# A change to a kernel

A Trainium2 kernel in raw Bass. Each change is traced through the code before it is run; then its result is given, and at the end why.

## The inputs

From the reference program:

~~~python
kernel_name = 'mk_macaron_d1_jaxref_r8_2928b3'
~~~

The reference program's inputs, by name, type and shape:

~~~text
L0_attn_hidden_states: float32 [8, 256, 128]
L0_attn_Wq: float32 [128, 128]
L0_attn_Wk: float32 [128, 128]
L0_attn_Wv: float32 [128, 128]
L0_attn_conv_q: float32 [128, 4]
L0_attn_conv_k: float32 [128, 4]
L0_attn_conv_v: float32 [128, 4]
L0_attn_Wb: float32 [128, 4]
L0_attn_fir_s: float32 [128, 3]
L0_attn_fir_m: float32 [128, 15]
L0_attn_fir_l: float32 [128, 64]
L0_attn_gW1: float32 [2688, 256]
L0_attn_gb1: float32 [256]
L0_attn_gW2: float32 [256, 20]
L0_attn_gb2: float32 [20]
L0_attn_log_tau: float32 [4]
L0_attn_eps_logit: float32 [4, 5]
L0_attn_norm_w: float32 [32]
L0_attn_Wo: float32 [128, 128]
L0_ffn_w1_w: float32 [512, 128]
L0_ffn_w1_s: float32 [512]
L0_ffn_w2_w: float32 [512, 128]
L0_ffn_w2_s: float32 [512]
L0_ffn_h1_w: float32 [512, 512]
L0_ffn_h1_s: float32 [512]
L0_ffn_h2_w: float32 [512, 512]
L0_ffn_h2_s: float32 [512]
L0_ffn_w3_w: float32 [128, 512]
L0_ffn_w3_s: float32 [128]
~~~

## The kernel

This version passes the check below. Parts that the changes do not touch are left out, as marked.

~~~python
from contextlib import ExitStack
import concourse.bass as bass
from concourse import mybir
ALU = mybir.AluOpType
ACT = mybir.ActivationFunctionType
AX_X = mybir.AxisListType.X
F32 = mybir.dt.float32
F32R = mybir.dt.float32r
B, L, D, H, P = 8, 256, 128, 4, 5
DH = D // H
HID = 512
KT = HID // 128
TILE = 512
NT = B * L // TILE
NCH = L // DH
TAPS = 4
NW = 2 * TAPS + 2
PAD = 4
HIST, WIN = 64, 96
LN_EPS, L2_EPS, RMS_EPS = 1e-5, 1e-6, 1e-5
HB, G = DH // 2, 2
NRING = 4
SPLIT = (4, 13)
def sums(q):
    return [(k, 2, q) for k in ("r1", "r2", "r3")]
def ffn_steps(f):
    last = f == 1
    s = [] if last else [("in", f, 0), ("in", f, 1), ("scan", f, 0)]
    s += [("mean", f, 0), ("mean", f, 1)]
    s += [("turn3", 2, 1), ("sq", 2, 9)] + sums(9) + [("turn", 2, 1)] if last else [("flag", f, 0), ("scan", f, 1)]
    s += [("var", f, 0), ("var", f, 1)]
    for a in range(0, NT, 2):
        b = a + 1
        more = a + 2 < NT
        if more and not last:
            s += [("up", f, a), ("flag", f, 1), ("up", f, b), ("in", f, a + 2), ("in", f, b + 2)]
        elif more:
            s += [("gate", 2, 2), ("gate", 2, 3), ("up", f, a), ("logit", 2, 2), ("logit", 2, 3), ("up", f, b)]
        else:
            s += [("up", f, a)] + ([("down", f, 1)] if last else []) + [("up", f, b)]
        if more and last:
            s += [("hid1", f, a), ("hid1", f, b), ("hid2", f, a), ("wo", 2, 2), ("wo", 2, 3), ("hid2", f, b), ("down", f, a),
                  ("mean", f, 2), ("mean", f, 3), ("var", f, 2), ("var", f, 3)]
        elif more:
            s += [("scan", f, 2), ("hid1", f, a), ("mean", f, a + 2), ("mean", f, b + 2), ("flag", f, 2), ("hid1", f, b),
                  ("var", f, a + 2), ("var", f, b + 2), ("hid2", f, a), ("hid2", f, b)]
        elif last:
            s += [("out", f, 0), ("out", f, 1), ("hid1", f, a), ("hid1", f, b), ("hid2", f, a), ("hid2", f, b)]
        else:
            s += [("hid1", f, a), ("mean", 2, 0), ("mean", 2, 1), ("gsum", f, 1), ("hid1", f, b),
                  ("var", 2, 0), ("var", 2, 1), ("hid2", f, a), ("hid2", f, b)]
        s += [] if more and last else [("down", f, a), ("down", f, b)]
        s += [("gsum", f, 0)] if more and not last else []
        s += [("out", f, a), ("out", f, b)] if last and not more else []
    return s
FIR_ORDER = (0, 1, 4, 5, 8, 9, 12, 13, 10, 11, 14, 15, 2, 3, 6, 7)
def att_steps():
    s = [("vproj", 2, 0)]
    for t in range(2):
        s += [("qkv", 2, t), ("vproj", 2, t + 1), ("mean", 2, t + 2), ("window", 2, 2 * t), ("window", 2, 2 * t + 1),
              ("var", 2, t + 2), ("sumsq", 2, t)]
    s += [("qkv", 2, 2), ("vproj", 2, 3), ("window", 2, 4), ("window", 2, 5), ("sumsq", 2, 2), ("qkv", 2, 3), ("gram", 2, 0), ("lmat", 2, 0),
          ("window", 2, 6), ("window", 2, 7), ("solve", 2, 0), ("sumsq", 2, 3)]
    fir = [("fir", 2, i) for i in FIR_ORDER]
    s += fir[0:4] + [("solve", 2, 1), ("gram", 2, 1), ("lmat", 2, 1), ("solve", 2, 2), ("xt", 2, 0)]
    s += [("token", 2, i) for i in (0, 1, 4, 5, 8, 9, 2, 3, 6, 7, 10, 11)]
    s += [("window", 2, i) for i in range(8, 16)] + fir[4:10]
    s += [("yy", 2, k) for k in range(4)] + [fir[10], ("turn4", 2, 0), ("turn4", 2, 1), ("sq", 2, 0), ("sq", 2, 1)] + sums(0)
    s += [("aq", 2, 0), ("r1", 2, 1), ("aq", 2, 1), ("r2", 2, 1), ("aq", 2, 2), ("r3", 2, 1), ("aq", 2, 3), ("sq", 2, 2),
          fir[11], ("bo", 2, 0), ("bo", 2, 1), ("sq", 2, 3), ("bo", 2, 2), ("bo", 2, 3)] + sums(2) + [("r1", 2, 3), ("first", 2, 0)]
    beside = {1: [fir[12], ("r2", 2, 3)], 2: [fir[13], ("r3", 2, 3), ("sq", 2, 4)], 3: [fir[14], ("r1", 2, 4)],
              4: [fir[15], ("numbers", 2, 0)], 5: [("r2", 2, 4)], 6: [("r3", 2, 4)], 7: []}
    for n in range(1, NCH):
        s += [("rec", 2, n)] + beside[n]
    s += [("turn3", 2, 0), ("sq", 2, 5), ("xt", 2, 1)] + [("yy", 2, k) for k in range(4, 8)] + sums(5) + [("turn", 2, 0)]
    s += [("sq", 2, 6), ("sq", 2, 7), ("aq", 2, 4), ("aq", 2, 5), ("gate", 2, 0), ("gate", 2, 1)] + sums(6) + sums(7)
    s += [("aq", 2, 6), ("aq", 2, 7), ("sq", 2, 8), ("logit", 2, 0), ("logit", 2, 1), ("r1", 2, 8), ("r2", 2, 8)]
    half = [None] + [("rec", 2, NCH + n) for n in range(1, NCH)]
    s += [("bo", 2, 4), ("bo", 2, 5), ("lturn", 2, 0), ("soft", 2, 0), ("bo", 2, 6), ("bo", 2, 7), ("r3", 2, 8), ("prob", 2, 0)]
    s += [("mul", 2, 0), ("first", 2, 1), half[1], ("addmix", 2, 0), ("mul", 2, 1), half[2], ("add", 2, 1), ("osq", 2, 1)]
    s += [half[3], ("rms", 2, 0), ("round", 2, 0), half[4], ("scale", 2, 0), half[5], ("wo", 2, 0), half[6], ("wo", 2, 1), half[7]]
    return s
STEPS = ffn_steps(0) + att_steps() + ffn_steps(1)
RING_A = {"in": 1, "flag": 1, "gsum": 1, "up": KT, "hid1": KT, "hid2": KT, "out": 1, "qkv": 3, "window": 1, "token": 1, "fir": 1,
          "yy": 1, "bo": 1, "gate": 2, "logit": 1, "addmix": 1}
RING_D = {"vproj": 1, "mean": 1, "var": 1, "up": KT, "down": 1, "sumsq": 2, "gram": H, "aq": 1, "rec": 1,
          "wo": 1}
def ring_of(step):
    kind, _, i = step
    return RING_A.get(kind, 0), RING_D.get(kind, 0)
def before(kinds, weight=lambda s: 1):
    out, n = {}, 0
    for s in STEPS:
        out[s] = n
        if s[0] in kinds:
            n += weight(s)
    return out, n
ANY = {s[0] for s in STEPS}
A_AT, _ = before(ANY, lambda s: ring_of(s)[0])
D_AT, _ = before(ANY, lambda s: ring_of(s)[1])
LAYERS = ("up", "hid1", "hid2")
SET_AT, _ = before(LAYERS)
USED_AT, _ = before(("hid1", "hid2", "down"))
USERS = [s for s in STEPS if s[0] in ("hid1", "hid2", "down")]
NORM_AT, _ = before(("mean",))
VAR_AT, _ = before(("var",))
UP_AT, _ = before(("up",))
STATS = ((4, 0), (0, 0), (1, 0), (2, 0), (4, 1), (3, 0), (0, 1), (1, 1), (2, 1), (3, 1))
LAST_STAT = (5, 9)
FILL = {("up", 1, 4): [("lturn", 1), ("soft", 1)], ("hid1", 0, 0): [("tanh", 1)], ("hid1", 0, 1): [("prob", 1)],
        ("hid1", 0, 2): [("mul", 2)], ("hid1", 0, 3): [("mul", 3)], ("hid1", 1, 0): [("add", 2)],
        ("hid1", 1, 3): [("add", 3)], ("hid2", 0, 0): [("osq", 2), ("rms", 1), ("scale", 1)], ("hid2", 0, 1): [("osq", 3)],
        ("hid2", 0, 3): [("wo", 2), ("wo", 3)]}
ACT_FILL, DVE_FILL = ("tanh", "osq"), ("lturn", "soft", "prob", "mul", "add", "rms", "scale", "wo")
NEXT_LN = [(k, 1, i) for k in ("mean", "var") for i in (2, 3)]
INNER = {("down", 1, 0), *NEXT_LN}
MAGIC = 0x5F3759DF
V = dict(s1=0, s2=4, g1=8, g2=12, s3=16, norm=17, ltau=18, gb2=19, gb1=20, epsl=22,
         atau=28, gbt=28, etau=29, eeps=30, lntau=35, s3h=36, itau=37, eps=38, rest=43, l2eps=44, lneps=45, rmseps=46,
         mtau=47, rt0=55, epsd=48, vtap=56)
NVEC = 27
ARENA = 38912
AO = dict(vacc0=5120, vacc1=8192, qs=0, ny=8960, kn=16384, vb=18432, kq=20480, ln=30208, vpad=34816,
          vk=0, bo=0, yu=4096, lmat0=32768, tinv0=33792, lmat1=6144, tinv1=7168, ssb=22016, alt=8192, vt0=24576, vt1=16384, aq1=19968, xt=14336, paths=24576,
          sq=36864, st=34816, stt=4096, hid=6144, hid0=16384, lg=18432, pl=4096, small=12288,
          osq=23552, oc=36864)
def program(nc, d, out):
    ctx = ExitStack()
    with ctx:
        def sb(name, shape, dt=F32, c=ctx):
            return c.enter_context(nc.sbuf_tensor(name, shape, dt))
        def sem(name):
            return ctx.enter_context(nc.semaphore(name))
        ps_a = [ctx.enter_context(nc.psum_tensor(f"ps_a{i}", [128, 512], F32)) for i in range(NRING)]
        ps_d = ctx.enter_context(nc.psum_tensor("ps_d", [128, NRING, 512], F32))
        x_t = sb("x_t", [128, B * L])
        ident = sb("ident", [128, 128])
# ... lines 138 to 179 left out
        fin = sb("fin", [128, 2, TILE], F32, c3)
# ... lines 181 to 185 left out
        def at(name, *shape):
            n = 1
            for s in shape:
                n *= s
            v = arena[:, AO[name]:AO[name] + n]
            if len(shape) == 1:
                return v
            names = "abcdef"[:len(shape)]
            return v.rearrange(f"p ({' '.join(names)}) -> p {' '.join(names)}", **dict(zip(names, shape)))
        def ln_bufs(f):
            if f == 1:
                v = at("paths", G, P, 2, TILE)
                return {k: v[:, 1, 1 + i] for i, k in enumerate(("xc", "sq", "y", "u"))}
            v = {0: ln_0, 2: at("ln", 8, TILE)}[f]
            return {k: v[:, 2 * i:2 * i + 2, :] for i, k in enumerate(("xc", "sq", "y", "u"))}
        gbuf = [ghbuf[:, 0:4], gbuf_1]
        hbuf = [ghbuf[:, 4:6], hbuf_1]
        store = [iobuf_1[:, i] for i in range(3)] + [wst_1[:, 5632:6144].rearrange("p (j c) -> p j c", j=4)]
# ... lines 204 to 215 left out
               at("aq1", 4, NCH, 2, DH))
        lmat, tinv = ([at(f"{name}{g}", DH, DH) for g in range(G)] for name in ("lmat", "tinv"))
        tmp_d, tmp_p = (at("xt", G, DH * DH)[:, g, 0:256] for g in range(G))
        pall = at("paths", G, P, DH, DH)[:, ::-1].rearrange("p g a t c -> p a g t c")
        paths = [pall[:, p] for p in range(P)]
        st = at("st", G, DH, 32)
        st_t = at("stt", B * L)
        hid = [at("hid0", 2, 2, TILE), at("hid", 2, 2, TILE)]
        pl = [at("pl", DH, 32), at("osq", DH, 32)]
        o_sq = at("osq", DH, DH)
        o_c = at("oc", 2 * TILE)
        sm = at("small", 1536)
        qs = at("qs", 10, TILE)
        vacc = [at(f"vacc{k}", 2, L) for k in range(2)]
        sq_p = at("sq", 2, DH, DH)
        lg = [at("lg", 2 * TILE), at("paths", G, P, 2 * TILE)[:, 1, 0]]
        names = ("ld_x ld_x2 ld_up ld_hid ld_vec ld_proj ld_gate ld_late ld_w2 ld_t0 ld_t1 st_out "
                 "consts eps_set mask_done ld_h1 low_seen up_round h1_round hid_round w2_round conv_round vec_act "
                 "pe_a act_a pe_d dve_d dve_lo act_hi act_sq act_t dve_xn xn_pad pad_zero "
                 "act_v act_ss act_nt dve_nrm pool_beta eye_done l_turned pool_inv inv_done path4 state act_l nums summed act_osq "
                 "st_zero act_stat dve_stat act_norm path3 st_turned ld_h2 act_exp dve_sub mixed dve_ms act_rms "
                 "o_turned dve_step act_step pool_step").split()
        S = {n: sem(n) for n in names}
        x_dram = d["x"].rearrange("(a j p) c -> a p j c", j=4, p=128)
        out_dram = out.rearrange("(a j p) c -> a p j c", j=4, p=128)
        tflat = toep[:, :, :, :, :].rearrange("p a h d x -> p (a h d x)")
        taps = tflat[:, 0:1024]
        proj = tflat[:, 1536:2048].rearrange("p (i n) -> p i n", i=4)
        conv_s = tflat[:, 2048:2048 + NW * 128].rearrange("p (i n) -> p i n", i=NW)
        gx_s = tflat[:, 3712:3968]
        mtmp = tflat[:, 3968:4224].rearrange("p (a b) -> p a b", a=2)
        lnb = {f: ln_bufs(f) for f in range(3)}
        ex5 = sm[:, 0:320].rearrange("p (a t c) -> p a t c", a=2, c=P)
        pr5 = sm[:, 320:640].rearrange("p (a t c) -> p a t c", a=2, c=P)
        mx, su = sm[:, 640:672], sm[:, 672:704]
        ms, var, rt, t2 = (sm[:, 704 + 32 * k:736 + 32 * k] for k in range(4))
        den = sm[:, 832:992].rearrange("p (t c) -> p t c", c=P)
        ny = at("ny", 4, TILE)
        def low_halves(lo, hi):
            return w_in[0][:, lo:hi].bitcast(mybir.dt.int16).rearrange("p (n x) -> p n x", x=2)[:, :, 0]
        def vc(name, i=0, n=1):
            return vec[:, V[name] + i:V[name] + i + n]
        def tile(ap, t):
            return ap[:, t * TILE:(t + 1) * TILE]
        def tile2(ap, g):
            return ap[:, 2 * g * TILE:2 * (g + 1) * TILE]
        def chunked(ap, t):
            g, o = t // 2, 64 * (t % 2)
            return ap[:, NCH * g:NCH * g + NCH, o:o + 64].rearrange("p n (b t) -> p b n t", b=2)
        def plain(ap):
            return ap.rearrange("p (b n t) -> p b n t", b=2, n=NCH)
        def x_ready(e, f, t):
            if f == 0:
                e.wait_ge(S["act_a"], A_AT[("in", 0, t)] + 1)
            elif f == 2:
                e.wait_ge(S["dve_d"], D_AT[("down", 0, t)] + 1)
            else:
                e.wait_ge(S["dve_d"], D_AT[("wo", 2, t)] + 1)
        def part_entry(e, f):
            if f == 2:
                e.wait_ge(S["dve_d"], D_AT[("down", 0, NT - 1)] + 1)
                e.wait_ge(S["act_a"], A_AT[("gsum", 0, 1)] + 1)
                e.wait_ge(S["conv_round"], 1)
        def set_free(e, j):
            if j >= 3:
                user = USERS[j - 3]
                if user[0] == "down":
                    e.wait_ge(S["pe_d"], D_AT[user] + 1)
                else:
                    e.wait_ge(S["pe_a"], A_AT[user] + KT)
        ENTRY = {("vproj", 2, 0): 2}
        def load_weights(e, stage, first, second, rest):
            e.dma_start(stage[:, 0:512], d["w1"]).then_inc(first, 16)
            e.dma_start(stage[:, 512:1024], d["w2"]).then_inc(first, 16)
            for k, o in (("h1", 1024), ("h2", 3072)):
                e.dma_start(stage[:, o:o + 2048].rearrange("p (k n) -> p k n", k=KT),
                            d[k].rearrange("(k p) n -> p k n", p=128)).then_inc(second if k == "h1" else rest, 16)
            e.dma_start(stage[:, 5120:5632].rearrange("p (k n) -> p k n", k=KT),
                        d["w3"].rearrange("(k p) n -> p k n", p=128)).then_inc(rest, 16)
        def load_toep(e, grp):
            for h in range(H):
                rows = bass.AP(d["fir"].tensor, d["fir"].offset + (4 * h + grp) * 384 * 8, [[24, WIN], [8, WIN], [1, 8]])
                e.dma_start(toep[0:WIN, grp % 2, h], rows).then_inc(S[f"ld_t{grp % 2}"], 16)
        blk = ctx.enter_context(nc.Block())
        @blk.sync
        def _(e):
            for a in range(2):
                e.dma_start(iobuf_0[:, a], x_dram[a]).then_inc(S["ld_x"], 16)
            load_weights(e, w_in[0], S["ld_up"], S["ld_h1"], S["ld_hid"])
            for a in range(2, NT):
                e.dma_start(iobuf_0[:, a], x_dram[a]).then_inc(S["ld_x2"], 16)
            e.dma_start(proj, d["proj"].rearrange("p (i n) -> p i n", i=4)).then_inc(S["ld_proj"], 16)
            e.dma_start(taps, d["taps"].to_broadcast([128, 1024])).then_inc(S["ld_proj"], 16)
            e.dma_start(gx_s, d["gW1"][0:D, :]).then_inc(S["ld_proj"], 16)
            e.dma_start(gate_2[:, :, :], d["gW2"].rearrange("(k p) n -> p k n", p=128)).then_inc(S["ld_late"], 16)
            e.dma_start(wo_w[:, :], d["Wo"]).then_inc(S["ld_late"], 16)
            for pair in range(2):
                if pair:
                    e.wait_ge(S["pe_a"], A_AT[("gsum", 0, 0)] + 1)
                for h2 in range(2):
                    r = D + 128 * (2 * pair + h2)
                    src = bass.AP(d["gW1"].tensor, d["gW1"].offset + r * 2 * D,
                                  [[2 * D, 128], [HID * 2 * D, P], [1, 2 * D]])
                    e.dma_start(g_rows[:, h2], src).then_inc(S["ld_gate"], 16)
            e.wait_ge(S["conv_round"], 1)
            e.wait_ge(S["mask_done"], 1)
            load_toep(e, 0)
            load_toep(e, 1)
            e.wait_ge(S["pe_d"], D_AT[("gram", 2, 1)] + H)
            for grp, last_use in ((2, 1), (3, 5), (0, 11), (1, 15)):
                e.wait_ge(S["pe_a"], A_AT[("fir", 2, last_use)] + 1)
                load_toep(e, grp)
            e.wait_ge(S["pe_a"], A_AT[("logit", 2, 1)] + 1)
            load_weights(e, w_in[1], S["ld_w2"], S["ld_h2"], S["ld_h2"])
            for t in range(NT):
                e.wait_ge(S["act_a"], A_AT[("out", 1, t)] + 1)
                e.dma_start(out_dram[t], store[t]).then_inc(S["st_out"], 16)
            e.wait_ge(S["st_out"], 16 * NT)
        @blk.gpsimd
        def _(e):
            step = [0]
            def own(ins):
                step[0] += 1
                ins.then_inc(S["pool_step"], 1)
                e.wait_ge(S["pool_step"], step[0])
            own(e.memset(vc("lneps"), LN_EPS))
            e.memset(vc("rt0"), 0.0).then_inc(S["eps_set"], 1)
            own(e.memset(ident[:, :], 0.0))
            own(e.memset(mean_w[:, :], 1.0 / D))
            own(e.memset(vc("l2eps"), L2_EPS))
            own(e.memset(vc("rmseps"), RMS_EPS))
            own(e.affine_select(out=ident[:, :], in_=ident[:, :], compare_op=ALU.not_equal, fill=1.0,
                                base=0, pattern=[[-1, 128]], channel_multiplier=1))
            e.tensor_tensor(cent_w[:, :], ident[:, :], mean_w[:, :], ALU.subtract).then_inc(S["consts"], 1)
            own(e.memset(head_w[:, :], 0.0))
            own(e.memset(pick[:, :], 0.0))
            own(e.memset(mtmp, 1.0))
            for q in range(4):
                own(e.memset(head_w[32 * q:32 * q + 32, 32 * q:32 * q + 32], 1.0))
# ... lines 355 to 361 left out
            e.tensor_scalar(pick[:, 16:19], pick[:, 16:19], 1.0 / DH, None, ALU.mult).then_inc(S["mask_done"], 1)
            e.wait_ge(S["pe_a"], A_AT[("up", 0, NT - 1)] + KT)
            e.wait_ge(S["pe_d"], D_AT[("up", 0, NT - 1)] + KT)
            own(e.memset(xnp[:, 0, :, 0:PAD].bitcast(F32), 0.0))
            e.memset(xnp[:, 1, :, 0:PAD].bitcast(F32), 0.0).then_inc(S["xn_pad"], 1)
# ... lines 367 to 369 left out
            for t in range(NT):
                beta = qs[:, 4 + t % 2]
                e.wait_ge(S["act_a"], A_AT[("qkv", 2, t)] + 3)
                own(e.tensor_scalar(beta, beta, 0.5, 0.5, ALU.mult, ALU.add))
                e.wait_ge(S["act_v"], t + 1)
# ... lines 375 to 379 left out
                if t == 1:
                    e.wait_ge(S["dve_xn"], VAR_AT[("var", 2, NT - 1)] + 1)
                    own(e.memset(at("tinv0", DH * DH), 0.0))
                    e.memset(at("tinv0", DH * DH)[:, 0:DH * DH:DH + 1], 1.0).then_inc(S["eye_done"], 1)
# ... lines 384 to 396 left out
            e.wait_ge(S["path4"], G)
            e.wait_ge(S["pe_a"], A_AT[("window", 2, 15)] + 1)
            e.memset(st[:, :, :, 4 * P:32], 0.0).then_inc(S["st_zero"], 1)
        @blk.scalar
        def _(e):
            step = [0]
            def own(ins):
                step[0] += 1
                ins.then_inc(S["act_step"], 1)
            def settle():
                e.wait_ge(S["act_step"], step[0])
            e.dma_start(vec[:, 0:NVEC], d["vec"][:, 0:NVEC]).then_inc(S["ld_vec"], 16)
            e.dma_start(vc("vtap", 0, TAPS), d["vec"][:, NVEC:NVEC + TAPS]).then_inc(S["ld_vec"], 16)
            e.wait_ge(S["eps_set"], 1)
            own(e.activation(vc("rt0"), vc("lneps"), ACT.Abs_reciprocal_sqrt))
            def numbers():
                e.wait_ge(S["ld_vec"], 32)
                own(e.activation(vc("atau"), vc("ltau"), ACT.Abs))
                settle()
                own(e.activation(vc("etau"), vc("atau"), ACT.Exp, scale=-1.0))
                own(e.activation(vc("eeps", 0, P), vc("epsl", 0, P), ACT.Exp, scale=-1.0))
                settle()
                e.activation(vc("lntau"), vc("etau"), ACT.Ln, bias=1.0).then_inc(S["vec_act"], 1)
            def squares(q):
                p, g = STATS[q]
                if q >= 2:
                    e.wait_ge(S["dve_stat"], q - 1)
                if p == 4:
                    e.wait_ge(S["path4"], G)
                if p == 3:
                    e.wait_ge(S["path3"], g + 1)
                e.activation(sq_p[:, q % 2], paths[p][:, g], ACT.Square).then_inc(S["act_stat"], 1)
            def preload(table):
                settle()
                own(e.activation(vc("rt0"), vc("lneps"), table))
            def late(kind, i):
                if kind == "soft":
                    e.wait_ge(S["dve_sub"], 1)
                    e.activation(ex5[:, 0], ex5[:, 0], ACT.Exp).then_inc(S["act_exp"], 1)
                    preload(ACT.Abs_reciprocal_sqrt)
                elif kind == "tanh":
                    e.wait_ge(S["dve_sub"], 2)
                    e.activation(ex5[:, 1], ex5[:, 1], ACT.Tanh, scale=0.5).then_inc(S["act_exp"], 1)
                elif kind == "osq":
                    r = slice(HB * (i % 2), HB * (i % 2) + HB)
                    e.wait_ge(S["summed"], i if i else 1)
                    e.activation(o_sq[:, r], paths[0][:, i // 2, r], ACT.Square).then_inc(S["act_osq"], 1)
                elif kind == "rms":
                    e.wait_ge(S["dve_ms"], 1)
                    e.activation(rt, var, ACT.Abs_reciprocal_sqrt).then_inc(S["act_rms"], 1)
                    preload(ACT.Sqrt)
            def mean(s):
                kind, f, i = s
                n, dd = NORM_AT[s], D_AT[s]
                if n >= 2:
                    e.wait_ge(S["dve_xn"], n - 1)
                e.wait_ge(S["pe_d"], dd + 1)
                e.activation(lnb[f]["sq"][:, i % 2], ps_d[:, dd % NRING], ACT.Square).then_inc(S["act_sq"], 1)
            def var_(s):
                kind, f, i = s
                dd = D_AT[s]
                e.wait_ge(S["pe_d"], dd + 1)
                own(e.activation(lnb[f]["y"][:, i % 2], ps_d[:, dd % NRING], ACT.Abs_reciprocal_sqrt,
                                 bias=vc("lneps")))
                settle()
                e.activation(lnb[f]["sq"][:, i % 2], lnb[f]["y"][:, i % 2], ACT.Square, scale=0.5 ** 0.5).then_inc(S["act_t"], 1)
            def next_norm():
                for s in NEXT_LN[0:2]:
                    mean(s)
                preload(ACT.Abs_reciprocal_sqrt)
                for s in NEXT_LN[2:4]:
                    var_(s)
            for s in STEPS:
# ... lines 470 to 479 left out
                    e.activation(tile(x_t, i), bank[:, :], ACT.Copy).then_inc(S["act_a"], 1)
# ... lines 481 to 512 left out
                elif kind == "gram":
                    e.wait_ge(S["pool_beta"], NT * (i + 1) // 2)
                    for h in range(H):
                        e.wait_ge(S["pe_d"], dd + h + 1)
                        e.activation(alt[i][:, h, :, 0], ps_d[:, (dd + h) % NRING].rearrange(
                            "p (n a t) -> p n a t", n=NCH, a=2)[:, :, 0], ACT.Copy).then_inc(S["act_l"], 1)
                elif kind in ("hid1", "hid2"):
                    j = SET_AT[s]
                    set_free(e, j)
                    for m in range(KT):
                        gi = KT * j + m
                        sc = vc("g1" if kind == "hid1" else "g2", m)
                        e.wait_ge(S["pe_a"], a + m + 1)
                        e.wait_ge(S["dve_lo"], gi - 3)
                        src = ps_a[(a + m) % NRING]
                        e.activation(gbuf[f][:, gi % 4], src[:, :], ACT.Gelu, scale=sc).then_inc(S["act_step"], 1)
                        step[0] += 1
                        e.activation(acts[f][:, j % 3, 0, m], src[:, :], ACT.Gelu, scale=sc).then_inc(S["act_a"], 1)
# ... lines 531 to 537 left out
                elif kind == "qkv":
# ... lines 539 to 541 left out
                    else:
                        e.wait_ge(S["pad_zero"], 1)
                    e.wait_ge(S["dve_d"], D_AT[("vproj", 2, i)] + 1)
                    e.activation(vpad[:, 2 * i:2 * i + 2, HIST:HIST + L], vacc[k2], ACT.Silu).then_inc(S["act_v"], 1)
                    for w in range(3):
# ... lines 547 to 555 left out
                elif kind == "sumsq":
                    for w in range(2):
                        y = ny[:, 2 * w + i % 2]
                        e.wait_ge(S["pe_d"], dd + w + 1)
                        own(e.activation(y, ps_d[:, (dd + w) % NRING], ACT.Abs_reciprocal_sqrt, bias=vc("l2eps")))
                        settle()
# ... lines 562 to 584 left out
                elif kind == "bo":
                    e.wait_ge(S["pe_a"], a + 1)
                    e.activation(bo[:, i // 4, :, i % 4].rearrange("p n x c -> p n (x c)"),
                                 bank[:, :].rearrange("p (n c) -> p n c", n=NCH), ACT.Copy).then_inc(S["act_a"], 1)
                elif kind == "sq":
                    squares(i)
# ... lines 591 to 596 left out
                elif kind == "round":
                    e.wait_ge(S["ld_w2"], 32)
                    e.wait_ge(S["ld_h2"], 48)
                    e.activation(w_f[1][:, :], w_in[1][:, 0:5632], ACT.Copy).then_inc(S["w2_round"], 1)
                elif kind == "gate":
                    if i >= 2:
                        e.wait_ge(S["pe_a"], A_AT[("logit", 2, i - 2)] + 1)
                    for m in range(2):
                        e.wait_ge(S["pe_a"], a + m + 1)
                        e.activation(hid[i // 2][:, i % 2, m], ps_a[(a + m) % NRING][:, :], ACT.Gelu,
                                     bias=vc("gb1", m)).then_inc(S["act_a"], 1)
                    if i == 3:
                        preload(ACT.Silu)
                elif kind == "logit":
                    if i == 0:
                        e.wait_ge(S["nums"], 1)
                    if i == 2:
                        e.wait_ge(S["o_turned"], 1)
                    e.wait_ge(S["pe_a"], a + 1)
                    e.activation(tile(lg[i // 2], i % 2), bank[:, :], ACT.Identity, bias=vc("gbt"), scale=vc("itau")
                                 ).then_inc(S["act_a"], 1)
                    if i == 1:
                        preload(ACT.Exp)
                elif kind == "addmix":
                    e.wait_ge(S["pe_a"], a + 1)
                    src = bank[:, :].rearrange("p (t c) -> p t c", c=DH)
                    own(e.activation(paths[0][:, i, 0:HB], src, ACT.Copy))
                    e.activation(o_sq[:, 0:HB], src, ACT.Square).then_inc(S["act_a"], 1)
                elif kind in ("soft", "osq", "rms"):
                    late(kind, i)
                elif kind == "out":
                    e.wait_ge(S["pe_a"], a + 1)
                    e.activation(store[i], bank[:, :].rearrange("p (j c) -> p j c", j=4), ACT.Copy
                                 ).then_inc(S["act_a"], 1)
        @blk.tensor
        def _(e):
            def take_a(n):
                if n >= NRING:
                    e.wait_ge(S["act_a"], n - NRING + 1)
                return ps_a[n % NRING]
            def take_d(n):
                if n >= NRING:
                    e.wait_ge(S["dve_d"], n - NRING + 1)
                return ps_d[:, n % NRING]
            any_low = {}
            def if_low(which, layer, s):
                if which not in any_low:
                    n = ("up", "hid1", "hid2").index(which)
                    e.wait_ge(S["act_a"], A_AT[("flag", 0, n)] + 1)
                    any_low[which] = e.value_load(low_any[0:1, n:n + 1], min_val=0, max_val=2 ** 23)
                with e.If(any_low[which] > 0):
                    layer(s, True)
                with e.If(any_low[which] < 1):
                    layer(s, False)
            def products(bank, f, r, acts_hi, acts_lo, low, start, stop):
                hi, lo = (acts_hi.bitcast(F32), acts_lo.bitcast(F32)) if low else (acts_hi, acts_lo)
                w = w_in[f][:, r] if low else w_f[f][:, r]
                e.matmul(bank, w, hi, start=start, stop=False)
                return e.matmul(bank, w, lo, start=False, stop=stop)
            def up(s, low):
                kind, f, i = s
                x = xn_f[f][:, i % 2]
                e.wait_ge(S["dve_xn"], VAR_AT[("var", f, i)] + 1)
                for m in range(KT):
                    for bank, o, done in ((take_a(A_AT[s] + m)[:, :], 0, "pe_a"), (take_d(D_AT[s] + m), 512, "pe_d")):
                        r = slice(o + 128 * m, o + 128 * m + 128)
                        products(bank, f, r, x[:, 0], x[:, 1], low, True, True).then_inc(S[done], 1)
            def down(s, low):
                kind, f, i = s
                c, bank = USED_AT[s], take_d(D_AT[s])
                x = acts[f][:, c % 3]
                for k in range(KT):
                    e.wait_ge(S["dve_lo"], KT * c + k + 1)
                    r = slice(5120 + 128 * k, 5120 + 128 * k + 128)
                    last = products(bank, f, r, x[:, 0, k], x[:, 1, k], low, k == 0, k == KT - 1)
                last.then_inc(S["pe_d"], 1)
            def hidden(s, low):
                kind, f, i = s
                a, c = A_AT[s], USED_AT[s]
                o = 1024 if kind == "hid1" else 3072
                for m in range(KT):
                    bank = take_a(a + m)
                    for k in range(KT):
                        if m == 0:
                            e.wait_ge(S["dve_lo"], KT * c + k + 1)
                        r = slice(o + 512 * k + 128 * m, o + 512 * k + 128 * m + 128)
                        last = products(bank[:, :], f, r, acts[f][:, c % 3, 0, k], acts[f][:, c % 3, 1, k], low,
                                        k == 0, k == KT - 1)
                    last.then_inc(S["pe_a"], 1)
                    if s == ("hid2", 1, 1) and m == 2:
                        wo(2)
                        wo(3)
                        down(("down", 1, 0), low)
# ... lines 690 to 693 left out
            def mean(s):
                kind, f, i = s
                x_ready(e, f, i)
                e.matmul(take_d(D_AT[s]), cent_w[:, :], tile(x_t, i), start=True, stop=True).then_inc(S["pe_d"], 1)
            def var_(s):
                kind, f, i = s
                e.wait_ge(S["act_sq"], NORM_AT[("mean", f, i)] + 1)
                e.matmul(take_d(D_AT[s]), mean_w[:, :], lnb[f]["sq"][:, i % 2], start=True, stop=True).then_inc(S["pe_d"], 1)
            def wo(i):
                e.wait_ge(S["o_turned"], i // 2 + 1)
                e.matmul(take_d(D_AT[("wo", 2, i)]), wo_w[:, :], tile(o_c, i % 2), start=True, stop=True).then_inc(S["pe_d"], 1)
            def sumsq(i):
                for w in range(2):
                    e.wait_ge(S["act_ss"], 2 * i + w + 1)
                    e.matmul(take_d(D_AT[("sumsq", 2, i)] + w), head_w[:, :], qs[:, 6 + 2 * w + i % 2], start=True, stop=True
                             ).then_inc(S["pe_d"], 1)
            e.wait_ge(S["consts"], 1)
            for _ in range(5):
                e.matmul(take_a(0)[:, 0:128], cent_w[:, :], mean_w[:, :], start=True, stop=True)
            for s in STEPS:
# ... lines 714 to 759 left out
                elif kind == "vproj":
                    e.wait_ge(S["dve_xn"], VAR_AT[("var", 2, i)] + 1)
                    bank = take_d(dd).rearrange("p (b t) -> p b t", b=2)
                    for n, (hw, hx) in enumerate(((0, 0), (0, 1), (1, 0))):
                        last = e.matmul(bank, conv_w[:, hw, 2 * TAPS], xnp[:, hx, 2 * i:2 * i + 2, PAD:PAD + L],
                                        start=n == 0, stop=n == 2)
                    last.then_inc(S["pe_d"], 1)
                elif kind == "qkv":
                    if i == 0:
# ... lines 769 to 781 left out
                elif kind in ("window", "token"):
                    if s == ("token", 2, 0):
                        e.wait_ge(S["pool_beta"], NT)
                    if s == ("window", 2, 0):
                        e.wait_ge(S["pad_zero"], 1)
# ... lines 787 to 797 left out
                elif kind == "gram":
                    e.wait_ge(S["pool_beta"], NT * (i + 1) // 2)
                    for h in range(H):
                        bank = take_d(dd + h)
                        r = slice(32 * h, 32 * h + 32)
                        for n in range(NCH):
                            for b in range(4):
                                c = slice(32 * b, 32 * b + 32)
                                last = e.matmul(bank[c, 64 * n:64 * n + 64].rearrange("p (a t) -> p a t", a=2),
                                                kn[r, NCH * i + n, c], kq[r, :, NCH * i + n, c],
                                                start=True, stop=True)
                        last.then_inc(S["pe_d"], 1)
                elif kind == "fir":
                    grp, half = i // 4, i // 2 % 2
                    if i == FIR_ORDER[8 * half]:
                        e.wait_ge(S["act_a"], A_AT[("window", 2, 8 * half + 7)] + 1)
                    if i % 2 == 0:
                        e.wait_ge(S[f"ld_t{grp % 2}"], 64 * (3 - grp // 2 if half else 1 + grp // 2))
                    bank = take_a(a)
                    for c4 in range(4):
# ... lines 818 to 823 left out
                elif kind == "yy":
                    g, h = i // 4, i % 4
                    e.wait_ge(S["inv_done"], g + 1)
                    e.wait_ge(S["act_a"], A_AT[("token", 2, 11)] + 1)
                    bank = take_a(a)
                    for n in range(NCH):
# ... lines 830 to 834 left out
                elif kind in ("aq", "bo"):
                    g, b = i // 4, i % 4
                    e.wait_ge(S["act_a"], A_AT[("yy", 2, 4 * g + 3)] + 1)
                    bank, r = take_d(dd) if kind == "aq" else take_a(a), slice(32 * b, 32 * b + 32)
                    for n in range(1 if kind == "aq" else 0, NCH):
                        for h in range(H):
                            c, o = slice(32 * h, 32 * h + 32), DH if kind == "aq" else 0
                            last = e.matmul(bank[c, 64 * n:64 * n + 64], yu[r, g, h, n, o:o + DH],
                                            alt[g][r, h, n, 1:3].rearrange("p x c -> p (x c)"), start=True, stop=True)
                    last.then_inc(S["pe_d" if kind == "aq" else "pe_a"], 1)
                elif kind == "rec":
                    g, n = i // NCH, i % NCH
                    if n == 1:
                        e.wait_ge(S["dve_d"], D_AT[("aq", 2, 4 * g + 3)] + 1)
                    e.wait_ge(S["state"], (NCH - 1) * g + n)
                    bank = take_d(dd)
                    for b in range(4):
                        for h in range(H):
                            r = slice(32 * h, 32 * h + 32)
                            last = e.matmul(bank[r, 64 * b:64 * b + 64].rearrange("p (x t) -> p x t", x=2), s_sb[r, g, b],
                                            aqs[g][r, b, n], start=True, stop=True)
                    last.then_inc(S["pe_d"], 1)
                elif kind == "gate":
                    if i == 2:
# ... lines 859 to 862 left out
                    for m in range(2):
                        c = slice(128 * m, 128 * m + 128)
                        bank = take_a(a + m)[:, :]
                        for n, (hw, hx) in enumerate(((0, 0), (0, 1), (1, 0))):
                            e.matmul(bank.rearrange("p (b t) -> p b t", b=2), gate_x[:, hw, c],
                                     xnp[:, hx, 2 * i:2 * i + 2, PAD:PAD + L], start=n == 0, stop=False)
                        e.matmul(bank, gate_s[:, c], tile(st_t, i), start=False, stop=True).then_inc(S["pe_a"], 1)
                elif kind == "logit":
                    bank = take_a(a)[:, :]
                    if i == 0:
                        e.wait_ge(S["ld_late"], 32)
                    for m in range(2):
                        e.wait_ge(S["act_a"], A_AT[("gate", 2, i)] + m + 1)
                        last = e.matmul(bank, gate_2[:, m, :], hid[i // 2][:, i % 2, m], start=m == 0, stop=m == 1)
                    last.then_inc(S["pe_a"], 1)
                elif kind == "addmix":
                    e.wait_ge(S["mixed"], 1)
                    bank = take_a(a)[:, :].rearrange("p (t c) -> p t c", c=DH)
                    for p in range(P):
                        last = e.matmul(bank, ident[:, :], paths[p][:, i, 0:HB], start=p == 0, stop=p == P - 1)
                    last.then_inc(S["pe_a"], 1)
                elif kind == "wo" and i < 2:
                    wo(i)
                elif kind == "out":
                    e.wait_ge(S["dve_d"], D_AT[("down", 1, i)] + 1)
                    bank = take_a(a)
                    for j in range(4):
                        last = e.transpose(bank[:, 128 * j:128 * j + 128], fin[:, i % 2, 128 * j:128 * j + 128], ident[:, :])
                    last.then_inc(S["pe_a"], 1)
        @blk.vector
        def _(e):
            step = [0]
            def own(ins):
                step[0] += 1
                ins.then_inc(S["dve_step"], 1)
            def settle():
                e.wait_ge(S["dve_step"], step[0])
            def numbers():
                e.wait_ge(S["vec_act"], 1)
                own(e.tensor_scalar(vc("mtau"), vc("ltau"), 0.0, 0.5, ALU.max, ALU.add))
                own(e.tensor_scalar(vc("epsd", 0, P), vc("eeps", 0, P), 1.0, 5.0, ALU.add, ALU.mult))
                settle()
                own(e.tensor_tensor(vc("mtau"), vc("mtau"), vc("lntau"), ALU.add))
                own(e.reciprocal(vc("eps", 0, P), vc("epsd", 0, P)))
                settle()
                own(e.reciprocal(vc("itau"), vc("mtau")))
                own(e.tensor_reduce(vc("rest"), vc("eps", 0, P), AX_X, ALU.add))
                settle()
                own(e.tensor_scalar(vc("rest"), vc("rest"), -1.0, 1.0, ALU.mult, ALU.add))
                e.tensor_tensor(vc("gbt"), vc("gb2"), vc("itau"), ALU.mult).then_inc(S["nums"], 1)
            def projections():
# ... lines 914 to 927 left out
                own(e.tensor_scalar(wo_w[:, :], wo_w[:, :], vc("norm"), None, ALU.mult))
            def refine(bank, half_y2, y, centred, src, eps, out, shape, done, freed):
                own(e.scalar_tensor_tensor(out=half_y2, in0=bank, scalar=eps, in1=half_y2, op0=ALU.add, op1=ALU.mult))
                e.scalar_tensor_tensor(out=src, in0=centred, scalar=-1.0, in1=y, op0=ALU.mult, op1=ALU.mult
                                       ).then_inc(S["dve_d"], done)
                e.wait_ge(S["dve_d"], freed)
                settle()
                for o, h, v in zip(out, shape(half_y2), shape(src)):
                    own(e.scalar_tensor_tensor(out=o, in0=h, scalar=1.5, in1=v, op0=ALU.subtract, op1=ALU.mult))
            def newton(rounds):
                for _ in range(rounds):
                    own(e.tensor_tensor(t2, rt, rt, ALU.mult))
                    settle()
                    own(e.scalar_tensor_tensor(out=t2, in0=t2, scalar=-0.5, in1=var, op0=ALU.mult, op1=ALU.mult))
                    settle()
                    own(e.scalar_tensor_tensor(out=rt, in0=t2, scalar=1.5, in1=rt, op0=ALU.add, op1=ALU.mult))
                    settle()
            def late(kind, i):
                if kind == "wo":
                    dd = D_AT[("wo", 2, i)]
                    e.wait_ge(S["pe_d"], dd + 1)
                    e.tensor_tensor(tile(x_t, i), tile(x_t, i), ps_d[:, dd % NRING], ALU.add).then_inc(S["dve_d"], 1)
                elif kind == "lturn":
                    e.wait_ge(S["act_a"], A_AT[("logit", 2, 2 * i + 1)] + 1)
                    own(e.transpose(pl[i].rearrange("p t c -> p (t c)"),
                                    lg[i].rearrange("p (x t) -> p t x", t=DH)))
# ... lines 954 to 995 left out
                elif kind == "rms":
                    if i == 0:
                        e.wait_ge(S["act_a"], A_AT[("addmix", 2, 0)] + 1)
                    e.wait_ge(S["act_osq"], (1, 3)[i])
                    own(e.tensor_reduce(ms, o_sq, AX_X, ALU.add))
# ... lines 1001 to 1012 left out
                elif kind == "scale":
# ... lines 1014 to 1019 left out
                    if i:
                        e.wait_ge(S["pe_d"], D_AT[("wo", 2, 1)] + 1)
                    e.transpose(o_c.rearrange("p (x t) -> p t x", t=DH), paths[0][:, i].rearrange("p t c -> p (t c)")
                                ).then_inc(S["o_turned"], 1)
            def substitute(first, last):
                for j in range(first, last):
# ... lines 1026 to 1036 left out
            def var_(s):
# ... lines 1038 to 1041 left out
                dm = D_AT[("mean", f, i)]
                done = 2 if dd == dm + 1 else (1, 3)[i % 2]
                refine(ps_d[:, dd % NRING], b["sq"], b["y"], ps_d[:, dm % NRING], b["xc"], LN_EPS, (b["u"],),
                       lambda ap: (ap,), done, dm + 1 if done == 1 else dd + 1)
                settle()
                if s == ("var", 2, 0):
                    e.wait_ge(S["pe_a"], A_AT[("up", 0, NT - 1)] + KT)
                    e.wait_ge(S["pe_d"], D_AT[("up", 0, NT - 1)] + KT)
                if f == 2:
                    hi, lo = (xnp[:, part, 2 * i:2 * i + 2, PAD:PAD + L] for part in range(2))
                    u = b["u"].rearrange("p (b t) -> p b t", b=2)
                else:
                    if i >= 2:
                        e.wait_ge(S["pe_d"], D_AT[("up", f, i - 2)] + KT)
                    hi, lo, u = xn_f[f][:, i % 2, 0], xn_f[f][:, i % 2, 1], b["u"]
                own(e.tensor_copy(hi, u))
                settle()
                e.tensor_tensor(lo, u, hi.bitcast(F32), ALU.subtract).then_inc(S["dve_xn"], 1)
            def down(s):
                kind, f, i = s
                dd = D_AT[s]
                e.wait_ge(S["pe_d"], dd + 1)
                if f == 1 and i >= 2:
                    e.wait_ge(S["pe_a"], A_AT[("out", 1, i - 2)] + 1)
                e.scalar_tensor_tensor(out=fin[:, i % 2] if f == 1 else tile(x_t, i), in0=ps_d[:, dd % NRING],
                                       scalar=vc("s3h"), in1=tile(x_t, i), op0=ALU.mult, op1=ALU.add
                                       ).then_inc(S["dve_d"], 1)
            for s in STEPS:
                kind, f, i = s
                if s in INNER:
                    continue
                a, dd = A_AT[s], D_AT[s]
                if s in ENTRY:
                    part_entry(e, ENTRY[s])
                if kind == "mean":
                    pass
                elif kind == "var":
                    var_(s)
                elif kind == "up":
                    j = SET_AT[s]
                    set_free(e, j)
                    for m in range(KT + 1):
                        if m < KT:
                            e.wait_ge(S["pe_d"], dd + m + 1)
                            e.wait_ge(S["act_a"], a + m + 1)
                            if KT * j + m >= 2:
                                e.wait_ge(S["dve_lo"], KT * j + m - 1)
                            e.scalar_tensor_tensor(out=hbuf[f][:, m % 2], in0=ps_d[:, (dd + m) % NRING],
                                                   scalar=vc("s2", m), in1=gbuf[f][:, (KT * j + m) % 4],
                                                   op0=ALU.mult, op1=ALU.mult).then_inc(S["dve_d"], 1)
                        if m:
                            e.wait_ge(S["act_hi"], UP_AT[s] * KT + m)
                            e.tensor_tensor(acts[f][:, j % 3, 1, m - 1], hbuf[f][:, (m - 1) % 2],
                                            acts[f][:, j % 3, 0, m - 1].bitcast(F32), ALU.subtract
                                            ).then_inc(S["dve_lo"], 1)
                        for k, n in FILL.get((kind, i, m), ()) if f else ():
                            late(k, n)
                    if s == ("up", 0, 1):
                        own(e.tensor_scalar(vc("s3h"), vc("s3"), 0.5, None, ALU.mult))
# ... lines 1101 to 1109 left out
                elif kind in ("hid1", "hid2"):
                    j = SET_AT[s]
                    for m in range(KT):
                        e.wait_ge(S["act_a"], a + m + 1)
                        e.tensor_tensor(acts[f][:, j % 3, 1, m], gbuf[f][:, (KT * j + m) % 4],
                                        acts[f][:, j % 3, 0, m].bitcast(F32), ALU.subtract).then_inc(S["dve_lo"], 1)
                        for k, n in FILL.get((kind, i, m), ()) if f else ():
                            if k in DVE_FILL:
# ... lines 1118 to 1126 left out
                elif kind == "vproj":
                    acc, z = vacc[i % 2], ps_d[:, dd % NRING].rearrange("p (b t) -> p b t", b=2)
                    e.wait_ge(S["pe_d"], dd + 1)
                    if i >= 2:
                        e.wait_ge(S["act_v"], i - 1)
                    own(e.tensor_scalar(acc, z, vc("vtap", TAPS - 1), None, ALU.mult))
                    for back in range(1, TAPS):
# ... lines 1134 to 1138 left out
                        else:
                            tap.then_inc(S["dve_d"], 1)
                elif kind == "sumsq":
                    k2 = i % 2
                    e.wait_ge(S["act_a"], A_AT[("qkv", 2, i)] + 3)
                    for w in range(2):
                        src, t, y = qs[:, 2 * w + k2], qs[:, 6 + 2 * w + k2], ny[:, 2 * w + k2]
# ... lines 1146 to 1151 left out
                elif kind == "gram":
                    mk = mask[:, 1].unsqueeze(1).to_broadcast([128, NCH, DH])
                    for h in range(H):
                        e.wait_ge(S["act_l"], H * i + h + 1)
                        e.tensor_tensor(alt[i][:, h, :, 1], ps_d[:, (dd + h) % NRING].rearrange(
                            "p (n a t) -> p n a t", n=NCH, a=2)[:, :, 1], mk, ALU.mult).then_inc(S["dve_d"], 1)
                elif kind == "lmat":
                    turned = e.transpose(lmat[i].rearrange("p i j -> p (i j)"),
# ... lines 1160 to 1233 left out
_OUT = (B * L, D)
def lay_out(x):
    import numpy as np
    def cols(name):
        return np.asarray(x[name]).reshape(-1, 128).T
# ... lines 1239 to 1247 left out
    vec = [cols("L0_ffn_w1_s"), cols("L0_ffn_w2_s"), cols("L0_ffn_h1_s"), cols("L0_ffn_h2_s"), cols("L0_ffn_w3_s"),
           np.tile(a["L0_attn_norm_w"], H)[:, None], np.repeat(a["L0_attn_log_tau"], DH)[:, None],
# ... lines 1250 to 1261 left out
def kernel(**inputs):
    import concourse.bacc as bacc
    from concourse.bass_utils import run_bass_kernel_spmd
    nc = bacc.Bacc("TRN2", target_bir_lowering=False, num_devices=1)
    arrays = lay_out(inputs)
    d = {k: nc.dram_tensor("in_" + k, v.shape, mybir.dt.from_np(v.dtype), kind="ExternalInput").ap() for k, v in arrays.items()}
    out = nc.dram_tensor("y", _OUT, F32, kind="ExternalOutput").ap()
    program(nc, d, out)
    r = run_bass_kernel_spmd(nc, [{"in_" + k: v for k, v in arrays.items()}], core_ids=[0])
    return r.results[0]["y"].reshape(B, L, D)
~~~

## The check

Each version is built for the chip and then run in the instruction-level simulator with its race detector on. The run must end, and the outputs must be finite and agree with the reference within bounds. A version can fail by a data race, a semaphore race, a deadlock, NaN or inf, wrong values, a read of memory that it has not written, or a refusal by the build. The simulator fills memory that was never written with NaN and refuses most reads of bytes that still belong to an earlier tile. The race detector takes semaphore waits and drains, with what follows from them, as order. Queue order serves between TensorE's matmuls and transposes, except in the row-tile case below; on another engine it does not order a compute instruction's write after an earlier compute instruction's read, whatever the distance. It also counts as data races, when nothing orders them, two engines on one PSUM bank and 32-partition quadrant, reads included; two matmuls from different row tiles of one tiling mode into one bank and quadrant; and two Pool instructions in which different Q7 cores both read or both write the same 16 partitions, the cores being counted from each operand's start partition. A wait on an engine's compute instruction covers its earlier compute instructions. Most reads of SBUF or PSUM bytes last written under another tensor's name are refused, padding included.

## Change 1, to the kernel above

~~~diff
--- before.py
+++ after.py
@@ -81,12 +81,15 @@
     s += [half[3], ("rms", 2, 0), ("round", 2, 0), half[4], ("scale", 2, 0), half[5], ("wo", 2, 0), half[6], ("wo", 2, 1), half[7]]
     return s
 STEPS = ffn_steps(0) + att_steps() + ffn_steps(1)
+LAST = (("down", 1, NT - 1), ("out", 1, NT - 1))
 RING_A = {"in": 1, "flag": 1, "gsum": 1, "up": KT, "hid1": KT, "hid2": KT, "out": 1, "qkv": 3, "window": 1, "token": 1, "fir": 1,
           "yy": 1, "bo": 1, "gate": 2, "logit": 1, "addmix": 1}
 RING_D = {"vproj": 1, "mean": 1, "var": 1, "up": KT, "down": 1, "sumsq": 2, "gram": H, "aq": 1, "rec": 1,
           "wo": 1}
 def ring_of(step):
     kind, _, i = step
+    if step in LAST:
+        return 2 * RING_A.get(kind, 0), 2 * RING_D.get(kind, 0)
     return RING_A.get(kind, 0), RING_D.get(kind, 0)
 def before(kinds, weight=lambda s: 1):
     out, n = {}, 0
@@ -327,10 +330,13 @@
                 load_toep(e, grp)
             e.wait_ge(S["pe_a"], A_AT[("logit", 2, 1)] + 1)
             load_weights(e, w_in[1], S["ld_w2"], S["ld_h2"], S["ld_h2"])
-            for t in range(NT):
+            for t in range(NT - 1):
                 e.wait_ge(S["act_a"], A_AT[("out", 1, t)] + 1)
                 e.dma_start(out_dram[t], store[t]).then_inc(S["st_out"], 16)
-            e.wait_ge(S["st_out"], 16 * NT)
+            for n in range(2):
+                e.wait_ge(S["act_a"], A_AT[LAST[1]] + n + 1)
+                e.dma_start(out_dram[NT - 1][:, 2 * n:2 * n + 2], store[NT - 1][:, 2 * n:2 * n + 2]).then_inc(S["st_out"], 16)
+            e.wait_ge(S["st_out"], 16 * (NT + 1))
         @blk.gpsimd
         def _(e):
             step = [0]
@@ -624,6 +630,12 @@
                     e.activation(o_sq[:, 0:HB], src, ACT.Square).then_inc(S["act_a"], 1)
                 elif kind in ("soft", "osq", "rms"):
                     late(kind, i)
+                elif s == LAST[1]:
+                    for n in range(2):
+                        e.wait_ge(S["pe_a"], a + n + 1)
+                        e.activation(store[i][:, 2 * n:2 * n + 2],
+                                     ps_a[(a + n) % NRING][:, 0:256].rearrange("p (j c) -> p j c", j=2), ACT.Copy
+                                     ).then_inc(S["act_a"], 1)
                 elif kind == "out":
                     e.wait_ge(S["pe_a"], a + 1)
                     e.activation(store[i], bank[:, :].rearrange("p (j c) -> p j c", j=4), ACT.Copy
@@ -665,6 +677,16 @@
                 kind, f, i = s
                 c, bank = USED_AT[s], take_d(D_AT[s])
                 x = acts[f][:, c % 3]
+                if s == LAST[0]:
+                    for n in range(2):
+                        half, cols = take_d(D_AT[s] + n)[:, 0:256], slice(256 * n, 256 * n + 256)
+                        for k in range(KT):
+                            if n == 0:
+                                e.wait_ge(S["dve_lo"], KT * c + k + 1)
+                            r = slice(5120 + 128 * k, 5120 + 128 * k + 128)
+                            last = products(half, f, r, x[:, 0, k, cols], x[:, 1, k, cols], low, k == 0, k == KT - 1)
+                        last.then_inc(S["pe_d"], 1)
+                    return
                 for k in range(KT):
                     e.wait_ge(S["dve_lo"], KT * c + k + 1)
                     r = slice(5120 + 128 * k, 5120 + 128 * k + 128)
@@ -883,6 +905,14 @@
                     last.then_inc(S["pe_a"], 1)
                 elif kind == "wo" and i < 2:
                     wo(i)
+                elif s == LAST[1]:
+                    for n in range(2):
+                        e.wait_ge(S["dve_d"], D_AT[LAST[0]] + n + 1)
+                        bank = take_a(a + n)
+                        for j in range(2):
+                            c = 256 * n + 128 * j
+                            last = e.transpose(bank[:, 128 * j:128 * j + 128], fin[:, i % 2, c:c + 128], ident[:, :])
+                        last.then_inc(S["pe_a"], 1)
                 elif kind == "out":
                     e.wait_ge(S["dve_d"], D_AT[("down", 1, i)] + 1)
                     bank = take_a(a)
@@ -1060,6 +1090,15 @@
             def down(s):
                 kind, f, i = s
                 dd = D_AT[s]
+                if s == LAST[0]:
+                    e.wait_ge(S["pe_a"], A_AT[("out", 1, i - 2)] + 1)
+                    for n in range(2):
+                        cols = slice(256 * n, 256 * n + 256)
+                        e.wait_ge(S["pe_d"], dd + n + 1)
+                        e.scalar_tensor_tensor(out=fin[:, i % 2, cols], in0=ps_d[:, (dd + n) % NRING, 0:256],
+                                               scalar=vc("s3h"), in1=tile(x_t, i)[:, cols], op0=ALU.mult, op1=ALU.add
+                                               ).then_inc(S["dve_d"], 1)
+                    return
                 e.wait_ge(S["pe_d"], dd + 1)
                 if f == 1 and i >= 2:
                     e.wait_ge(S["pe_a"], A_AT[("out", 1, i - 2)] + 1)
~~~

### Trace

1. Hunks in diff order.
 - `LAST` and `ring_of`: the steps `("down",1,3)` and `("out",1,3)` (NT = 2048/512 = 4) now weigh 2 in rings D and A. Touches `A_AT`, `D_AT`.
 - Sync: the store loop runs t = 0..2, then two half stores of `store[3]`; the final wait becomes 16*5 = 80 on `st_out`.
 - ACT `out` 3: two copies of 256 columns from two ring A banks, `act_a` +2.
 - PE `down` 3: two accumulation groups of 256 columns in two ring D banks, `pe_d` +2.
 - PE `out` 3: two pairs of transposes in two ring A banks, `pe_a` +2.
 - DVE `down` 3: two instructions into halves of `fin[:, 1]`, `dve_d` +2.

2. Does the extra weight shift any other step? The tail of `ffn_steps(1)` with a = 2 is up 2, down 1, up 3, out 0, out 1, hid1 2, hid1 3, hid2 2, hid2 3, down 2, down 3, out 2, out 3. No ring D step follows down 3 and no ring A step follows out 3. `before` stores `out[s] = n` before adding, so every old index is unchanged. For down, `2 * RING_A.get(kind, 0)` is 0, so out 2's index also stands. `LAST` is defined ahead of the `before` calls. No shift.

3. PE down 3, with n = `D_AT[down 3]`. Entry n-1 is down 2; entries n-2 to n-5 are up 3. `take_d(n)` waits `dve_d` >= n-3, and `take_d(n+1)` waits `dve_d` >= n-2, so entry n-3, the previous user of bank (n+1)%4, has been consumed by DVE. DVE did up 3 long before, so these waits are reachable. The second half's wait needs nothing from down 3 itself, so no cycle forms.

4. Do the two accumulation groups harm each other? Group 0 runs k = 0..3 with start only on the first product of k = 0 and stop on the last product of k = 3. Group 1 repeats this in another bank. The Trainium skill's PSUM page says that a first matmul clears bits over its own 2 KiB bank and written quadrants; `ps_d[:, m]` holds 512 fp32, exactly one bank. Group 1 therefore leaves group 0's sums alone, and DVE may read bank n%4 while PE writes bank (n+1)%4. No bank conflict.

5. Operands: `x[:, 0, k, cols]` is `acts[f][:, c%3, 0, k, 0:256]`, then 256:512. The matching weight slice is 5120+128k in both halves, ending at 5632. The output is 256 columns and the moving operand is 256 columns. In the low branch `bitcast(F32)` keeps 4-byte elements. Both branches of a low/high choice increment `pe_d` twice, since the `LAST` code is inside `down` for either value of `low`. The dispatch of down in the step loop is left out; the printed definition takes `(s, low)` as before.

6. Is `dve_lo` still waited for every k? With n = 0 all four waits KT*c+1 to KT*c+4 are issued. For n = 1 none are issued, but the same PE stream has already passed the highest. Each `acts` slot's producer is covered. Could `acts` be overwritten between halves, or could `set_free` trust a first increment too early? There are 24 sets and 24 users; the largest j is 23, so `USERS[20]` is the last consulted, which is hid2 2. Down 3 is user 23 and is never consulted. Closed.

7. DVE down 3. It waits `pe_a` >= `A_AT[("out",1,1)]+1`, so the transposes of out 1 have finished reading `fin[:, 1]` before either half is written. Then for n = 0 it waits `pe_d` >= dd+1 and for n = 1 dd+2, where the PE increments land on the last matmul of each half. The reads are `ps_d[:, (dd+n)%4, 0:256]`, the columns just written. The addend is `tile(x_t, 3)[:, cols]`, matching cols 0:256 and 256:512. Its writer, the DVE add of wo 3, is ordered through `dve_d` to PE's mean 3 (`x_ready`), and back through `pe_d`. The old form had one PSUM input and one SBUF input; the new one also does, with fp32 written to SBUF. Legal.

8. Would the skipped `e.wait_ge(S["pe_d"], dd + 1)` matter? The branch returns before it, but carries its own waits. `dve_d` goes from n (after down 2) to n+1 and n+2, all incremented by one engine.

9. PE out 3, with a = `A_AT[out 3]`. Entry a-1 is out 2; a-2 to a-5 are hid2 3. `take_a(a)` waits `act_a` >= a-3 and `take_a(a+1)` waits a-2; both name hid2 3's evacuations, already independent of out 3. Before each pair, `dve_d` >= n+1 or n+2 holds, so `fin[:, 1, 0:256]` or `fin[:, 1, 256:512]` is complete. Could PE transpose half 0 while DVE writes half 1? The SBUF bytes are disjoint: c = 0, 128 against cols 256 onward. The PSUM bytes are also in other rings.

10. ACT out 3: for n = 0 it waits `pe_a` >= a+1, reads `ps_a[a%4][:, 0:256]`; for n = 1 it waits a+2 and reads `ps_a[(a+1)%4]`. While ACT reads the first bank, PE writes the second; these are different tensors of one bank each. The branch sits before `kind == "out"`, so the generic copy is not issued as well. It uses the same `a` as the neighbours, and its output [128, 2, 128] matches the rearranged input.

11. Row mapping. Original: transpose j lands in `store[:, j]`. New: half n, local j takes c = 256n+128j and lands in `store[3][:, 2n+j]`; `out_dram[3][:, 2n:2n+2]` has the same j axis. All four blocks are covered: 0, 1, 2, 3.

12. Sync. For n = 0 it waits `act_a` >= a+1, for n = 1 a+2; the DMA reads only its half of `store[3]` while ACT may write the other half. Those bytes are `wst_1[:, 5632:6144]`, past the 5632 columns read as weights, so a low-branch down cannot be reading them. Both halves are written under that name before being read.

13. Could `st_out` be met early? Stores: 3 + 2 = 5, each +16, so 80 in total, equal to 16*(NT+1). The skill's DMA page warns about two DMAs in flight sharing a semaphore with an intermediate wait; here the only wait is for the whole sum, which needs every engine's completion. Neither short nor long.

14. Weighing. No fault emerged. The riskiest new access is PE's write of the second half bank (n+1)%4 while DVE works; it is closed by `take_d(D_AT[s] + n)` for its former reader, and by separate banks for the concurrent read. Next is DVE's writing `fin[:, 1, 256:512]` beside the transposes of half 0, closed by disjoint columns and `D_AT[LAST[0]] + n + 1`. The forecast is that the version passes; the residue is the omitted dispatch lines.

Verdict before the run: it passes the check (chance of passing: 93 in 100).

### Result

The version passed the check. It also gave the right result on a Trainium2 chip.

## Why change 1 passed

A near version failed with a data race:

~~~text
PsumBankConflict: PSUM bank conflict (core 0): DVE READ(ps_d) and the earlier PE WRITE(ps_d) both use PSUM bank 5, partitions 0-31, and nothing orders them: the earlier instruction is PE instruction #2585 and engine DVE is only synchronized with PE instructions through #2577.
Prior Instruction I-5612 :  PE Matmult out=[dt.float32@ps_d_set+768:[[2048, 128], [1, 256]]] in=[dt.float32r@acts1_set+12032:[[12288, 128], [1, 256]], dt.float32r@w_f1_set+5504:[[5632, 128], [1, 128]]] start_tensor_calc=False stop_tensor_calc=True tile_size=(128, 128) tile_position=(0, 0)  update:S[pe_d]++1
[cut]
~~~

From that version to this one (the hunks that bear on the fault; 3 others are left out):

~~~diff
--- before.py
+++ after.py
@@ -82,4 +82,5 @@
     return s
 STEPS = ffn_steps(0) + att_steps() + ffn_steps(1)
+LAST = (("down", 1, NT - 1), ("out", 1, NT - 1))
 RING_A = {"in": 1, "flag": 1, "gsum": 1, "up": KT, "hid1": KT, "hid2": KT, "out": 1, "qkv": 3, "window": 1, "token": 1, "fir": 1,
           "yy": 1, "bo": 1, "gate": 2, "logit": 1, "addmix": 1}
@@ -88,4 +89,6 @@
 def ring_of(step):
     kind, _, i = step
+    if step in LAST:
+        return 2 * RING_A.get(kind, 0), 2 * RING_D.get(kind, 0)
     return RING_A.get(kind, 0), RING_D.get(kind, 0)
 def before(kinds, weight=lambda s: 1):
@@ -630,10 +631,10 @@
                 elif kind in ("soft", "osq", "rms"):
                     late(kind, i)
-                elif s == ("out", 1, NT - 1):
-                    halves = bank[:, :].rearrange("p (j c) -> p j c", j=4)
-                    e.wait_ge(S["half_turn"], 1)
-                    e.activation(store[i][:, 0:2], halves[:, 0:2], ACT.Copy).then_inc(S["half_copy"], 1)
-                    e.wait_ge(S["pe_a"], a + 1)
-                    e.activation(store[i][:, 2:4], halves[:, 2:4], ACT.Copy).then_inc(S["act_a"], 1)
+                elif s == LAST[1]:
+                    for n in range(2):
+                        e.wait_ge(S["pe_a"], a + n + 1)
+                        e.activation(store[i][:, 2 * n:2 * n + 2],
+                                     ps_a[(a + n) % NRING][:, 0:256].rearrange("p (j c) -> p j c", j=2), ACT.Copy
+                                     ).then_inc(S["act_a"], 1)
                 elif kind == "out":
                     e.wait_ge(S["pe_a"], a + 1)
@@ -677,14 +678,13 @@
                 c, bank = USED_AT[s], take_d(D_AT[s])
                 x = acts[f][:, c % 3]
-                if s == LAST:
-                    for n, done in enumerate(("half_down", "pe_d")):
-                        cols = slice(256 * n, 256 * n + 256)
+                if s == LAST[0]:
+                    for n in range(2):
+                        half, cols = take_d(D_AT[s] + n)[:, 0:256], slice(256 * n, 256 * n + 256)
                         for k in range(KT):
                             if n == 0:
                                 e.wait_ge(S["dve_lo"], KT * c + k + 1)
                             r = slice(5120 + 128 * k, 5120 + 128 * k + 128)
-                            last = products(bank[:, cols], f, r, x[:, 0, k, cols], x[:, 1, k, cols], low,
-                                            k == 0, k == KT - 1)
-                        last.then_inc(S[done], 1)
+                            last = products(half, f, r, x[:, 0, k, cols], x[:, 1, k, cols], low, k == 0, k == KT - 1)
+                        last.then_inc(S["pe_d"], 1)
                     return
                 for k in range(KT):
@@ -906,14 +906,16 @@
                 elif kind == "wo" and i < 2:
                     wo(i)
+                elif s == LAST[1]:
+                    for n in range(2):
+                        e.wait_ge(S["dve_d"], D_AT[LAST[0]] + n + 1)
+                        bank = take_a(a + n)
+                        for j in range(2):
+                            c = 256 * n + 128 * j
+                            last = e.transpose(bank[:, 128 * j:128 * j + 128], fin[:, i % 2, c:c + 128], ident[:, :])
+                        last.then_inc(S["pe_a"], 1)
                 elif kind == "out":
-                    if i == NT - 1:
-                        e.wait_ge(S["half_fin"], 1)
-                    else:
-                        e.wait_ge(S["dve_d"], D_AT[("down", 1, i)] + 1)
+                    e.wait_ge(S["dve_d"], D_AT[("down", 1, i)] + 1)
                     bank = take_a(a)
                     for j in range(4):
-                        if i == NT - 1 and j == 2:
-                            last.then_inc(S["half_turn"], 1)
-                            e.wait_ge(S["dve_d"], D_AT[("down", 1, i)] + 1)
                         last = e.transpose(bank[:, 128 * j:128 * j + 128], fin[:, i % 2, 128 * j:128 * j + 128], ident[:, :])
                     last.then_inc(S["pe_a"], 1)
@@ -1089,11 +1091,12 @@
                 kind, f, i = s
                 dd = D_AT[s]
-                if s == LAST:
+                if s == LAST[0]:
                     e.wait_ge(S["pe_a"], A_AT[("out", 1, i - 2)] + 1)
-                    for n, (ready, done) in enumerate((("half_down", "half_fin"), ("pe_d", "dve_d"))):
+                    for n in range(2):
                         cols = slice(256 * n, 256 * n + 256)
-                        e.wait_ge(S[ready], dd + 1 if n else 1)
-                        e.scalar_tensor_tensor(out=fin[:, i % 2, cols], in0=ps_d[:, dd % NRING, cols], scalar=vc("s3h"),
-                                               in1=tile(x_t, i)[:, cols], op0=ALU.mult, op1=ALU.add).then_inc(S[done], 1)
+                        e.wait_ge(S["pe_d"], dd + n + 1)
+                        e.scalar_tensor_tensor(out=fin[:, i % 2, cols], in0=ps_d[:, (dd + n) % NRING, 0:256],
+                                               scalar=vc("s3h"), in1=tile(x_t, i)[:, cols], op0=ALU.mult, op1=ALU.add
+                                               ).then_inc(S["dve_d"], 1)
                     return
                 e.wait_ge(S["pe_d"], dd + 1)
~~~

The easiest place to break is DVE evacuating the first half of `down` 3 while PE is still multiplying the second. The rule, from the check and the Trainium skill's PSUM page, goes by bank and 32-partition quadrant, so disjoint columns do not help. Here `take_d(D_AT[s] + n)[:, 0:256]` gives each half its own bank of `ps_d`. DVE waits `dd + n + 1` and reads `(dd + n) % NRING`, and the doubled weight in `ring_of` makes both ring entries counted.

The near version kept one bank, with `products(bank[:, cols], ...)`, and released DVE on `half_down`. The message's `ps_d_set+768` is 512 + 256: the second bank of `ps_d`, columns 256 onward. `w_f1_set+5504` is 5120 + 3*128, so k = 3, and it stops the group. The second half has 4*2 = 8 products, and #2577 + 8 = #2585: DVE was ordered only through the end of the first half. The DVE read is not printed as an instruction, but it is likely the `n = 0` `scalar_tensor_tensor`.

The near version's `out` 3 had the same shape: ACT could copy `halves[:, 0:2]` while PE transposed j = 2 and 3 into that bank. The message does not name that pair (not run). Here `take_a(a + n)` separates them.

The trace in hindsight. The forecast was right. Step 4 decided it: DVE may read bank n%4 while PE writes bank (n+1)%4, which is exactly what the near version lacked. Step 10 closes the same risk between ACT and PE. The recount agrees: 24 users with `USERS[20]` = hid2 2; ring D entries n-2 to n-5 are up 3; ring A entries a-2 to a-5 are hid2 3; `st_out` reaches 80. Step 12 leans on the left-out binding of `w_in[1]` to `wst_1`, and step 5 on the left-out dispatch of `down`. The pass shows no fault from either in the simulated run, and the chip run gave the right result.

To carry over. When one PSUM result is split so that another engine can drain the first part while TensorE produces the second, check that the parts lie in different banks (or quadrants), not merely different columns, and that ring indices and waits count each part.
